# A change to a kernel

A Trainium2 kernel in Tile for eight cores. Each change is traced through the code before it is run; then its result is given, and at the end why.

## The inputs

From the reference program:

~~~python
kernel_name = 'mk_recurrent_d1_jaxref_r2_1e5ea2'
~~~

The reference program's inputs, by name, type and shape, before any split over the cores:

~~~text
L0_attn_x: bfloat16 [16, 1024, 512]
L0_attn_W_el: bfloat16 [512, 24]
L0_attn_b_el: bfloat16 [24]
L0_attn_W_le: bfloat16 [24, 512]
L0_attn_b_le: bfloat16 [512]
L0_ffn_router_w: bfloat16 [8, 512]
L0_ffn_expert_weights: bfloat16 [8, 512, 512]
~~~

## The kernel

This version passes the check below.

~~~python
import math
import numpy as np
import concourse.bass as bass
import concourse.tile as tile
from concourse import mybir
from concourse.replica_groups import logical_to_physical_core_id, get_dma_mask_from_physical
from concourse.libnrt import PhysicalAddress
BF = mybir.dt.bfloat16
F16 = mybir.dt.float16
F32 = mybir.dt.float32
I32 = mybir.dt.int32
U32 = mybir.dt.uint32
A = mybir.AluOpType
AF = mybir.ActivationFunctionType
X = mybir.AxisListType.X
_GOLAY_A = np.array([[1, 1, 1, 0, 1, 1, 1, 0, 0, 0, 1, 1], [1, 1, 0, 1, 1, 1, 0, 0, 0, 1, 1, 0], [1, 0, 1, 1, 1, 0, 0, 0, 1, 1, 0, 1], [0, 1, 1, 1, 0, 0, 0, 1, 1, 0, 1, 1], [0, 0, 0, 0, 1, 1, 1, 1, 1, 1, 1, 1], [1, 1, 1, 1, 0, 0, 0, 0, 0, 0, 0, 0], [0, 0, 0, 0, 1, 1, 1, 1, 0, 0, 0, 0], [1, 1, 0, 0, 1, 1, 0, 0, 1, 1, 0, 0], [1, 0, 1, 0, 1, 0, 1, 0, 1, 0, 1, 0], [0, 1, 0, 1, 0, 1, 0, 1, 0, 1, 0, 1], [1, 0, 0, 1, 1, 0, 0, 1, 1, 0, 0, 1], [0, 1, 1, 0, 0, 1, 1, 0, 0, 1, 1, 0]], dtype=np.float32)
N0 = 9
ND, T = 1, 16
NT = ND + T
U = 2 * T + 7
LEAD = 8
CHUNKS = [(0, 1), (1, 3), (3, 5), (5, 7), (7, 9), (9, 11), (11, 13), (13, 15), (15, 16), (16, 17)]
EARLY = 4
LANDED = (NT - CHUNKS[EARLY][0]) * 7 * 512
SHARED = 136 * 512
class Region:
    def __init__(self, tile_, start):
        self.tile_, self.top, self.rings = tile_, start, {}
    def tile(self, shape, dt, name, bufs=1):
        if name not in self.rings:
            n = 1
            for k in shape[1:]:
                n *= k
            n = n * (2 if dt in (F32, I32) else 1)
            self.rings[name] = [self.top, n, 0]
            self.top += (n + 31) // 32 * 32 * bufs
            assert self.top <= SHARED, (name, self.top)
        ring = self.rings[name]
        o = ring[0] + ring[2] % bufs * ((ring[1] + 31) // 32 * 32)
        ring[2] += 1
        ap = self.tile_[:, o:o + ring[1]]
        if dt != BF:
            ap = ap.bitcast(dt)
        if len(shape) == 2:
            return ap
        names = "abcd"[:len(shape) - 1]
        return ap.rearrange("p (" + " ".join(names) + ") -> p " + " ".join(names), **dict(zip(names, shape[1:])))
def input_shard_spec():
    return {}
def _tables():
    n = np.arange(512)
    basis = np.zeros((512, 512))
    f = np.zeros(512)
    row = 0
    for k in range(257):
        s = math.sqrt((1.0 if k in (0, 256) else 2.0) / 512)
        basis[row] = s * np.cos(2 * np.pi * ((n * k) % 512) / 512)
        f[row] = k / 512.0
        row += 1
        if 0 < k < 256:
            basis[row] = s * np.sin(2 * np.pi * ((n * k) % 512) / 512)
            f[row] = k / 512.0
            row += 1
    assert row == 512
    ka = (f.astype(np.float32) + np.float32(1e-8)).astype(np.float32)
    H = np.concatenate([_GOLAY_A.T, np.eye(12, dtype=np.float32)], axis=1)
    hb = np.zeros((128, 128))
    ob = np.zeros((128, 128))
    for j in range(4):
        hb[32 * j:32 * j + 24, 32 * j:32 * j + 12] = H.T
        ob[32 * j:32 * j + 12, 32 * j:32 * j + 12] = 1.0
    t16 = basis.reshape(4, 128, 512).transpose(1, 0, 2).reshape(128, 2048).astype(np.float16)
    lx = np.log(np.array([2.0, 4.0, 8.0, 16.0, 32.0], dtype=np.float32)).astype(np.float64)
    den = 5 * np.sum(lx * lx) - np.sum(lx) ** 2
    coef = -(5 * lx - np.sum(lx)) / den
    ka4 = ka.reshape(4, 128).T
    p = np.arange(128)
    tok = p[:, None] + 128 * np.arange(16)[None]
    rev8 = np.tile((8.0 - np.arange(8))[None], (128, 1))
    e = 8 * p[:, None] + np.arange(8)[None]
    msk = np.stack([(e < c) * 1.0 for c in (4, 16, 64, 256, 1024)], axis=1)
    mean = msk / np.array([4.0, 16.0, 64.0, 256.0, 1024.0])[None, :, None]
    rowm = ((p[:, None] // 64) == (p[None, :] // 64)) / 512.0
    t32 = np.concatenate([ka4, ka4 * ka4, np.tile(coef[None], (128, 1)), rev8, tok, msk.reshape(128, 40), mean.reshape(128, 40), rowm, np.ones((128, 128))], axis=1).astype(np.float32)
    trim = (p[:, None] < p[None, :]) * 1.0 - 1.0
    iota = np.tile(p[None], (128, 1))
    tb = np.concatenate([np.eye(128), hb, ob, trim, np.ones((128, 128)), iota, iota[:, :64] + 1, (p % 8)[:, None]], axis=1).astype(np.float32)
    return t16, t32, tb
def kernel(tc, ins, outs):
    nc = tc.nc
    v = nc.vector
    x_in = ins["L0_attn_x"][:, :, :].flatten_outer_dims()
    out = outs[0][:, :, :].flatten_outer_dims()
    w_el, b_el = ins["L0_attn_W_el"], ins["L0_attn_b_el"]
    w_le, b_le = ins["L0_attn_W_le"], ins["L0_attn_b_le"]
    w_r, w_e = ins["L0_ffn_router_w"], ins["L0_ffn_expert_weights"]
    t16, t32, tb = _tables()
    d16 = nc.inline_tensor(t16, name="tab16")
    d32 = nc.inline_tensor(t32, name="tab32")
    db = nc.inline_tensor(tb.astype(mybir.dt.np(BF)), name="tabb")
    xscr = nc.dram_tensor("xscr", [T * 128, 512], BF)
    yscr = nc.dram_tensor("yscr", [U * 128, 512], BF)
    early = [nc.dram_tensor(f"land{i}", [8, 128, (t1 - t0) * 512], BF) for i, (t0, t1) in enumerate(CHUNKS[:EARLY])]
    with (
        tc.sbuf_pool(name="one", bufs=1) as one,
        tc.psum_pool(name="pt", bufs=2) as pt,
        tc.psum_pool(name="p1", bufs=1) as p1,
        tc.psum_pool(name="pe", bufs=2) as pe,
        tc.psum_pool(name="ps", bufs=2) as ps,
    ):
        pid = nc.partition_id()
        xd = one.tile([128, 8], BF, name="xd")
        nc.scalar.dma_start(out=xd[:], in_=x_in[0:2, :].rearrange("r (q j) -> (r q) j", j=8))
        tab32 = one.tile([128, 373], F32, name="tab32")
        nc.scalar.dma_start(out=tab32[:], in_=d32[:, :])
        ka, ka2, coef, rev8, tokid = tab32[:, 0:4], tab32[:, 4:8], tab32[:, 8:13], tab32[:, 13:21], tab32[:, 21:37]
        msk, mean1 = (tab32[:, 37 + 40 * i:77 + 40 * i].rearrange("p (a b) -> p a b", b=8) for i in range(2))
        rowm, ones32 = tab32[:, 117:245], tab32[:, 245:373]
        tabb = one.tile([128, 833], BF, name="tabb")
        nc.scalar.dma_start(out=tabb[:], in_=db[:, :])
        ident, hb, ob, trim, ones = (tabb[:, 128 * i:128 * i + 128] for i in range(5))
        iota, iota1, ecol = tabb[:, 640:768], tabb[:, 768:832], tabb[:, 832:833]
        wr = one.tile([8, 512], BF, name="wr")
        nc.scalar.dma_start(out=wr[:], in_=w_r[:, :])
        AT = one.tile([128, 4, 512], F16, name="AT")
        gA = one.tile([128, 4, 512], F16, name="gA")
        PQ = one.tile([128, 2, 2, 256], F16, name="PQ")
        ww = one.tile([128, 3, 2, 24], F16, name="ww")
        wlf = one.tile([128, 4, 512], F16, name="wlf")
        CW = one.tile([128, 4, 32], F16, name="CW")
        W = one.tile([128, 8, 4, 512], BF, name="W")
        both = one.tile([128, SHARED], BF, name="both")
        wel = one.tile([128, 4, 24], BF, name="wel")
        wrT = one.tile([128, 4, 8], BF, name="wrT")
        wle = one.tile([128, 4, 512], BF, name="wle")
        belb = one.tile([128, 1], BF, name="belb")
        bel = one.tile([128, 1], F32, name="bel")
        def land(i, r):
            if i < EARLY:
                return early[i][r]
            t0, t1 = CHUNKS[i]
            o = ((t0 - CHUNKS[EARLY][0]) * 7 + (r - 1) * (t1 - t0)) * 512
            return both[:, o:o + (t1 - t0) * 512]
        def program(m):
            nt = NT if m else N0
            mem = Region(both, 0 if m else LANDED)
            def tl(shape, name, dt=F32):
                return mem.tile(shape, dt, f"{name}_{m}")
            xs, sv = (mem.tile([128, nt, 512], BF, k) for k in ("xs", "sv"))
            xT = mem.tile([128, 4, nt * 128], BF, "xT")
            if m:
                xv = x_in[bass.ds((pid + 6) % 7 * (NT * 128), NT * 128), :].rearrange("(p j) d -> p j d", p=128)
            else:
                xv = x_in[7 * NT * 128:7 * NT * 128 + N0 * 128, :].rearrange("(p j) d -> p j d", p=128)
            cuts = [0, 1, 5, 9, 13, 17] if m else [0, 3, 6, 9]
            groups = list(zip(cuts[:-1], cuts[1:]))
            for i, (t0, t1) in enumerate(groups):
                nc.sync.dma_start(out=xs[:, t0:t1, :], in_=xv[:, t0:t1, :])
            nc.sync.dma_start(out=AT[:], in_=d16[:, :].rearrange("p (c m) -> p c m", c=4))
            for e in range(8):
                nc.sync.dma_start(out=W[:, e], in_=w_e[e].rearrange("(c p) o -> p c o", p=128))
            nc.sync.dma_start(out=wel[:], in_=w_el[:, :].rearrange("(c p) o -> p c o", p=128))
            nc.gpsimd.memset(wle[:], 0.0)
            nc.gpsimd.memset(belb[:], 1.0)
            nc.gpsimd.memset(CW[:], 0.0)
            for j in range(4):
                nc.sync.dma_start(out=wle[32 * j:32 * j + 24, j, :], in_=w_le[:, :])
                nc.sync.dma_start(out=wle[32 * j + 24:32 * j + 25, j, :], in_=b_le[:].rearrange("(o d) -> o d", o=1))
                nc.sync.dma_start(out=belb[32 * j:32 * j + 24, :], in_=b_el[:].rearrange("(d o) -> d o", o=1))
            mhalf = tl([128, 1], "mhalf")
            nc.gpsimd.memset(mhalf[:], -0.5)
            def rstd(rs, var, power):
                nc.gpsimd.tensor_scalar(rs, var, 1e-5, None, op0=A.add)
                nc.gpsimd.tensor_tensor(rs, rs, power, op=A.pow)
            G = nc.gpsimd if m else v
            rs1, dc, sq, ss = tl([128, 1], "rsum"), tl([128, 8], "dc"), tl([128, 8], "sq"), tl([128, 1], "ss")
            v.tensor_reduce(rs1[:], xd[:], axis=X, op=A.add)
            pm = p1.tile([128, 16], F32, name="sm")
            nc.tensor.matmul(pm[:, 0:1], lhsT=rowm, rhs=rs1[:], start=True, stop=True)
            v.tensor_scalar(dc[:], xd[:], pm[:, 0:1], None, op0=A.subtract)
            v.scalar_tensor_tensor(sq[:], dc[:], 1.0, dc[:], op0=A.mult, op1=A.mult, accum_out=ss[:])
            nc.tensor.matmul(pm[:, 1:2], lhsT=rowm, rhs=ss[:], start=True, stop=True)
            rd = tl([128, 1, 1], "rd")
            v.tensor_copy(ss[:], pm[:, 1:2])
            rstd(rd[:, 0, :], ss[:], mhalf[:])
            G.tensor_scalar(dc[:], dc[:], rd[:, 0, :], None, op0=A.mult)
            m5, c5, g5, cnt = tl([128, 5, 8], "m5"), tl([128, 5], "c5"), tl([128, 5, 8], "g5"), tl([128, 5], "cnt")
            dcb = dc[:].unsqueeze(1).to_broadcast([128, 5, 8])
            G.tensor_tensor(m5[:], dcb, mean1, op=A.mult)
            v.tensor_reduce(c5[:], m5[:], axis=X, op=A.add)
            nc.tensor.matmul(pm[:, 2:7], lhsT=ones32, rhs=c5[:], start=True, stop=True)
            v.tensor_tensor(g5[:], dcb, pm[:, 2:7].unsqueeze(2).to_broadcast([128, 5, 8]), op=A.is_gt)
            G.tensor_tensor(g5[:], g5[:], msk, op=A.mult)
            v.tensor_reduce(c5[:], g5[:], axis=X, op=A.add)
            nc.tensor.matmul(pm[:, 8:13], lhsT=ones32, rhs=c5[:], start=True, stop=True)
            v.tensor_scalar_max(cnt[:], pm[:, 8:13], 1.0)
            order, fence = [], {}
            def filter_rows():
                nc.scalar.activation(cnt[:], cnt[:], AF.Ln)
                G.tensor_tensor(cnt[:], cnt[:], coef, op=A.mult)
                D, od, aa, bb = (tl([128, 1], k) for k in ("D", "od", "aa", "bb"))
                v.tensor_reduce(D[:], cnt[:], axis=X, op=A.add)
                G.tensor_scalar(D[:], D[:], 1.0, 2.0, op0=A.max, op1=A.min)
                G.tensor_scalar(od[:], D[:], 0.2, 1.0, op0=A.mult, op1=A.add)
                G.tensor_tensor(od[:], od[:], D[:], op=A.mult)
                G.tensor_scalar(aa[:], D[:], 0.5, 1.0, op0=A.mult, op1=A.add)
                G.tensor_scalar_mul(bb[:], D[:], 0.1)
                th, gk = tl([128, 2, 4], "th"), tl([128, 4], "gk")
                G.tensor_scalar(th[:, 0, :], ka, aa[:], od[:], op0=A.mult, op1=A.add)
                G.tensor_scalar(th[:, 0, :], th[:, 0, :], -1.0, math.pi, op0=A.mult, op1=A.add)
                G.tensor_scalar(th[:, 1, :], ka2, bb[:], od[:], op0=A.mult, op1=A.add)
                G.tensor_tensor(th[:, 1, :], th[:, 1, :], ka, op=A.subtract)
                G.tensor_scalar(th[:, 1, :], th[:, 1, :], -1.0, math.pi / 2, op0=A.mult, op1=A.add)
                sin = nc.scalar.activation(th[:], th[:], AF.Sin)
                order.append(sin.ins)
                G.tensor_tensor(gk[:], th[:, 0, :], th[:, 1, :], op=A.mult)
                for c in range(4):
                    nc.scalar.activation(gA[:, c, :], AT[:, c, :], AF.Copy, scale=gk[:, c:c + 1])
            def build_c():
                nc.gpsimd.tensor_tensor(wlf[:, :, 0:256], wle[:, :, 0:256], wle[:, :, 256:512], op=A.add)
                nc.gpsimd.tensor_tensor(wlf[:, :, 256:512], wle[:, :, 0:256], wle[:, :, 256:512], op=A.subtract)
                nc.gpsimd.tensor_tensor(ww[:, 0], wel[:, 0:2, :], wel[:, 2:4, :], op=A.add)
                nc.gpsimd.tensor_tensor(ww[:, 1], wel[:, 0:2, :], wel[:, 2:4, :], op=A.subtract)
                nc.gpsimd.tensor_tensor(ww[:, 2], wel[:, 2:4, :], wel[:, 0:2, :], op=A.subtract)
                for mc in range(2):
                    pc = ps.tile([128, 512], F32, name="ps")
                    for c in range(4):
                        nc.tensor.matmul(pc[:], lhsT=AT[:, c, mc * 128:(mc + 1) * 128], rhs=gA[:, c, :], start=c == 0, stop=c == 3)
                    half = mem.tile([128, 512], F32, "half")
                    nc.scalar.activation(half, pc[:], AF.Copy, scale=0.5)
                    v.tensor_tensor(PQ[:, 0, mc, :], half[:, 0:256], half[:, 256:512], op=A.add)
                    v.tensor_tensor(PQ[:, 1, mc, :], half[:, 0:256], half[:, 256:512], op=A.subtract)
                pcw = p1.tile([128, 4, 24], F32, name="sm")
                for mc in range(4):
                    o = mc % 2 * 128
                    for q in range(2):
                        for c in range(2):
                            nc.tensor.matmul(pcw[:, mc, :], lhsT=PQ[:, q, c, o:o + 128], rhs=ww[:, q * (1 + mc // 2), c, :], start=q + c == 0, stop=q + c == 2)
                v.tensor_copy(CW[:, :, 0:24], pcw[:])
            pw = pt.tile([128, 4, 8], BF, name="tp")
            for c in range(4):
                nc.tensor.transpose(pw[:, c, :], wr[:, c * 128:(c + 1) * 128], ident[0:8, 0:8])
            v.tensor_copy(wrT[:], pw[:])
            def tsl(t):
                return slice(t * 128, (t + 1) * 128)
            pls = {}
            sts = {}
            def stats(g):
                t0, t1 = groups[g]
                n = t1 - t0
                st, mv, rs = (mem.tile([128, n, k], F32, f"{nm}{m}{n}", 2) for nm, k in (("st", 6), ("mv", 2), ("rs", 1)))
                for j in range(n):
                    v.bn_stats(st[:, j, :], xs[:, t0 + j, :])
                    v.bn_aggr(mv[:, j, :], st[:, j, :])
                    yield
                rstd(rs[:], mv[:, :, 1:2], mhalf[:].unsqueeze(1).to_broadcast([128, n, 1]))
                sts[g] = (mv, rs)
            def ln(g, other=()):
                t0, t1 = groups[g]
                n = t1 - t0
                mv, rs = sts[g]
                other = iter(other)
                xn = mem.tile([128, n, 512], BF, f"xn{m}{n}", 3 if n > 3 else 2)
                key = ("sp" if g and m else g)
                if key not in pls:
                    pls[key] = p1.tile([128, T if key == "sp" else n, 8], F32, name="pl")
                pl, off = pls[key], (ND if key == "sp" else t0)
                for j in range(n):
                    t = t0 + j
                    next(other, None)
                    v.tensor_scalar(xn[:, j, :], xs[:, t, :], mv[:, j, 0:1], rs[:, j, :], op0=A.subtract, op1=A.mult)
                    tp = pt.tile([128, 4, 128], BF, name="tp")
                    for c in range(4):
                        nc.tensor.transpose(tp[:, c, :], xn[:, j, c * 128:(c + 1) * 128], ident)
                    nc.scalar.copy(xT[:, :, tsl(t)], tp[:])
                    for c in range(4):
                        logit = nc.tensor.matmul(pl[:, t - off, :], lhsT=xT[:, c, tsl(t)], rhs=wrT[:, c, :], start=c == 0, stop=c == 3)
                fence["ln"] = logit.ins
                for _ in other:
                    pass
                if key == "sp":
                    nc.scalar.dma_start(out=xscr[(t0 - ND) * 128:(t1 - ND) * 128, :].rearrange("(j p) d -> p j d", p=128), in_=xn[:])
            def top2(pl, n, tag):
                def t_(shape, name, dt=F32):
                    return tl(shape, name + tag, dt)
                def bc(ap):
                    return ap.unsqueeze(2).to_broadcast([128, n, 8])
                mx, d = t_([128, n], "mx"), t_([128, n, 8], "d")
                v.tensor_reduce(mx[:], pl[:], axis=X, op=A.max)
                v.tensor_tensor(d[:], pl[:], bc(mx[:]), op=A.subtract)
                ky, km = t_([128, n, 8], "ky"), t_([128, n], "km")
                OH = t_([128, 2, n, 8], "OH", BF)
                rv = rev8.unsqueeze(1).to_broadcast([128, n, 8])
                v.scalar_tensor_tensor(ky[:], d[:], 0.0, rv, op0=A.is_equal, op1=A.mult)
                v.tensor_reduce(km[:], ky[:], axis=X, op=A.max)
                v.tensor_tensor(OH[:, 0], ky[:], bc(km[:]), op=A.is_equal)
                d2, m2, kz, kn = t_([128, n, 8], "dd"), t_([128, n], "m2"), t_([128, n, 8], "kz"), t_([128, n], "kn")
                v.scalar_tensor_tensor(d2[:], OH[:, 0], -3e38, d[:], op0=A.mult, op1=A.add)
                v.tensor_reduce(m2[:], d2[:], axis=X, op=A.max)
                v.tensor_tensor(kz[:], d2[:], bc(m2[:]), op=A.is_equal)
                v.tensor_tensor(kz[:], kz[:], rv, op=A.mult)
                v.tensor_reduce(kn[:], kz[:], axis=X, op=A.max)
                v.tensor_tensor(OH[:, 1], kz[:], bc(kn[:]), op=A.is_equal)
                def weights():
                    ex, sm, p0, r1 = t_([128, n, 8], "ex"), t_([128, n], "sm"), t_([128, n], "p0"), t_([128, n], "r1")
                    nc.scalar.activation(ex[:], d[:], AF.Exp)
                    nc.scalar.activation(r1[:], m2[:], AF.Exp)
                    v.tensor_reduce(sm[:], ex[:], axis=X, op=A.add)
                    v.reciprocal(p0[:], sm[:])
                    p1v, tot, w0, bi = t_([128, n], "p1v"), t_([128, n], "tot"), t_([128, n], "w0"), t_([128, n], "bi")
                    v.tensor_tensor(p1v[:], p0[:], r1[:], op=A.mult)
                    v.scalar_tensor_tensor(tot[:], p0[:], 1e-6, p1v[:], op0=A.add, op1=A.add)
                    v.reciprocal(tot[:], tot[:])
                    v.tensor_tensor(w0[:], p0[:], tot[:], op=A.mult)
                    v.tensor_tensor(bi[:], p1v[:], r1[:], op=A.mult)
                    v.tensor_tensor(bi[:], bi[:], p0[:], op=A.add)
                    v.tensor_tensor(bi[:], bi[:], w0[:], op=A.mult)
                    return w0, r1, bi
                return OH, weights
            dw = {}
            def dense_weights(t0, n, key):
                OH, weights = top2(pls[key], n, f"g{key}")
                w0, r1, bi = weights()
                w1, wt = tl([128, n], f"w1g{key}"), tl([128, n, 8], f"wtg{key}")
                tmp = tl([128, n, 8], f"wug{key}")
                v.tensor_tensor(w1[:], w0[:], r1[:], op=A.mult)
                v.tensor_tensor(wt[:], OH[:, 0], w0[:].unsqueeze(2).to_broadcast([128, n, 8]), op=A.mult)
                v.tensor_tensor(tmp[:], OH[:, 1], w1[:].unsqueeze(2).to_broadcast([128, n, 8]), op=A.mult)
                v.tensor_tensor(wt[:], wt[:], tmp[:], op=A.add)
                for j in range(n):
                    dw[t0 + j] = (wt[:, j, :], bi[:, j:j + 1])
            rt = {}
            def route():
                OH, weights = top2(pls["sp"], T, "sp")
                def flat(t):
                    return t[:].rearrange("p a b -> p (a b)")
                ntok = tl([128, 16], "ntok")
                nc.gpsimd.tensor_scalar(ntok[:], tokid, -1.0, None, op0=A.mult)
                reset, onev = tl([128, 8, T], "reset", BF), tl([128, 8 * T], "onev", BF)
                nc.gpsimd.memset(reset[:], 1.0)
                nc.gpsimd.memset(reset[:, :, 0:1], 0.0)
                nc.gpsimd.memset(onev[:], 1.0)
                mk, ce = tl([128, 8, T], "mk", BF), tl([128, 8, T], "ce", BF)
                v.tensor_tensor(mk[:].rearrange("p e t -> p t e"), OH[:, 0], OH[:, 1], op=A.add)
                v.tensor_tensor_scan(flat(ce), flat(reset), flat(mk), 0.0, op0=A.mult, op1=A.add)
                pr = p1.tile([128, 2, 8, T], F32, name="sm")
                pr0, pr1 = (pr[:, i].rearrange("p e t -> p (e t)") for i in range(2))
                nc.tensor.matmul(pr0, lhsT=ones, rhs=flat(ce), start=True, stop=True)
                nc.tensor.matmul(pr1, lhsT=trim, rhs=flat(mk), start=True, stop=False)
                nc.tensor.matmul(pr1, lhsT=ones, rhs=flat(ce), start=False, stop=True)
                tI, OI = tl([128, 8, T], "tI", I32), tl([128, 8, T + 1], "OI", I32)
                nc.gpsimd.memset(OI[:, :, 0:1], 0)
                v.tensor_single_scalar(tI[:], pr[:, 0], 127.0, op=A.add)
                v.tensor_single_scalar(OI[:, :, 1:T + 1], tI[:], 7, op=A.arith_shift_right)
                dO, inc, z = tl([128, T, 8], "dO"), tl([128, T, 8], "inc"), tl([128, T, 8], "z")
                v.tensor_tensor(dO[:].rearrange("p t e -> p e t"), OI[:, :, 1:T + 1], OI[:, :, 0:T], op=A.subtract)
                v.tensor_tensor_scan(flat(inc), onev[:], flat(dO), 0.0, op0=A.mult, op1=A.add)
                zs, cur = tl([128, 8, T], "zs"), tl([128, 8, T], "cur")
                nc.gpsimd.memset(zs[:, :, 0:1], 0.0)
                v.tensor_tensor(zs[:, :, 1:T].rearrange("p e t -> p t e"), dO[:, 0:T - 1, :], inc[:, 0:T - 1, :], op=A.mult)
                v.tensor_tensor_scan(flat(cur), flat(reset), flat(zs), 0.0, op0=A.mult, op1=A.max)
                D1, ng, be = tl([128, 8, T], "D1"), tl([128, 8, T], "ng"), tl([128, 8, T], "be")
                v.scalar_tensor_tensor(D1[:], OI[:, :, 0:T], -128.0, pr[:, 1], op0=A.mult, op1=A.add)
                v.tensor_single_scalar(ng[:], D1[:], 0.0, op=A.is_lt)
                v.scalar_tensor_tensor(be[:], ng[:], 128.0, D1[:], op0=A.mult, op1=A.add)
                def pick(S, src, dst):
                    v.tensor_tensor(S[:], OH[:], src[:].rearrange("p e t -> p t e").unsqueeze(1).to_broadcast([128, 2, T, 8]), op=A.mult)
                    v.tensor_reduce(dst[:], S[:].rearrange("p k t e -> p (k t) e"), axis=X, op=A.add)
                S, bf, af = tl([128, 2, T, 8], "S"), tl([128, 2 * T], "bf"), tl([128, 2 * T], "af")
                pick(S, be, bf)
                gi_, ae = tl([128, 8, T], "gi_"), tl([128, 8, T], "ae")
                v.tensor_tensor(gi_[:].rearrange("p e t -> p t e"), inc[:], dO[:], op=A.subtract)
                v.scalar_tensor_tensor(D1[:], D1[:], 0.0, gi_[:], op0=A.is_ge, op1=A.mult)
                v.scalar_tensor_tensor(ae[:], cur[:], -1.0, ng[:], op0=A.add, op1=A.mult)
                v.tensor_tensor(ae[:], ae[:], D1[:], op=A.add)
                Sa = tl([128, 2, T, 8], "Sa")
                pick(Sa, ae, af)
                Ao = tl([128, 2 * T, U], "Ao", F16)
                v.tensor_tensor(Ao[:], iota[:, 0:U].unsqueeze(1).to_broadcast([128, 2 * T, U]), af[:].unsqueeze(2).to_broadcast([128, 2 * T, U]), op=A.is_equal)
                nbf = tl([128, 2 * T], "nbf")
                v.tensor_scalar_mul(nbf[:], bf[:], -1.0)
                pidx = p1.tile([128, U], F32, name="sm")
                for i in range(2 * T):
                    Bo = mem.tile([128, 128], F16, "Bo", 14)
                    if i % 5 == 4:
                        nc.scalar.activation(Bo[:], iota, AF.Abs, bias=nbf[:, i:i + 1])
                        nc.scalar.activation(Bo[:], Bo[:], AF.Relu, bias=tokid[:, i % T:i % T + 1], scale=ntok[:, i % T:i % T + 1])
                    else:
                        v.tensor_scalar(Bo[:], iota, bf[:, i:i + 1], tokid[:, i % T:i % T + 1], op0=A.is_equal, op1=A.mult)
                    mm = nc.tensor.matmul(pidx[:], lhsT=Bo[:], rhs=Ao[:, i, :], start=i == 0, stop=i == 2 * T - 1)
                fence["route"] = mm.ins
                gi = tl([128, U], "gi", I32)
                last = v.tensor_copy(gi[:], pidx[:])
                zz, zc = tl([128, 8 * T], "zz"), tl([128, 1], "zc")
                v.tensor_tensor(z[:], dO[:], inc[:], op=A.mult)
                v.tensor_tensor(zz[:], flat(z), ident[:, 0:8 * T], op=A.mult)
                v.tensor_reduce(zc[:], zz[:], axis=X, op=A.add)
                ou = tl([128, U], "ou", BF)
                v.tensor_scalar(ou[:], iota1[:, 0:U], zc[:], None, op0=A.is_equal)
                pu = p1.tile([1, U], F32, name="pl")
                nc.tensor.matmul(pu[:], lhsT=ecol, rhs=ou[:], start=True, stop=True)
                ei = one.tile([1, U], I32, name="ei")
                v.tensor_copy(ei[:], pu[:])
                sI = tl([128, 2 * T], "sI", I32)
                v.scalar_tensor_tensor(sI[:], af[:], 128.0, bf[:], op0=A.mult, op1=A.add)
                fence["gi"] = last.ins
                with tc.issue_after(last.ins):
                    w0, r1, bi = weights()
                rt.update(gi=gi, ei=ei, sI=sI, w0=w0, r1=r1, bi=bi)
            cors = {}
            def golay(t0, ng, k):
                n, R = k * 128, 32 * ng
                pb = ps.tile([128, 512], F32, name="ps")
                for g in range(ng):
                    for c in range(4):
                        o = (t0 + g * k) * 128
                        nc.tensor.matmul(pb[32 * g:32 * g + 32, 0:n], lhsT=CW[:, c, :], rhs=xT[:, c, o:o + n], start=c == 0, stop=c == 3, tile_position=(0, 32 * g), skip_group_check=True)
                bits, syn, cor = (tl([128, n], f"{q}{t0}", BF) for q in ("bits", "syn", "cor"))
                v.tensor_scalar(bits[0:R], pb[0:R, 0:n], bel[0:R], 0.0, op0=A.add, op1=A.is_gt)
                pb = ps.tile([128, 512], F32, name="ps")
                nc.tensor.matmul(pb[0:R, 0:n], lhsT=hb[0:R, 0:R], rhs=bits[0:R], start=True, stop=True)
                v.tensor_single_scalar(syn[0:R], pb[0:R, 0:n], 0.5, op=A.is_gt)
                pb = ps.tile([128, 512], F32, name="ps")
                nc.tensor.matmul(pb[0:R, 0:n], lhsT=ob[0:R, 0:R], rhs=syn[0:R], start=True, stop=True)
                v.scalar_tensor_tensor(syn[0:R], pb[0:R, 0:n], 3.5, syn[0:R], op0=A.is_le, op1=A.mult)
                v.tensor_tensor(cor[0:R], bits[0:R], syn[0:R], op=A.not_equal)
                v.tensor_scalar_mul(cor[0:R], cor[0:R], 0.5)
                for i in range(ng * k):
                    cors[t0 + i] = (cor, i // k, i % k, R)
            uvs = {}
            def fold(t):
                uv = uvs[t] = mem.tile([128, 2, 2, 128], F16, "uv", 3)
                for q, op in ((0, A.add), (1, A.subtract)):
                    v.tensor_tensor(uv[:, q], xT[:, 0:2, tsl(t)], xT[:, 2:4, tsl(t)], op=op)
            def filt(t):
                cor, g, j, R = cors[t]
                uv = uvs.pop(t)
                p = ps.tile([128, 512], F32, name="ps")
                for q in range(2):
                    o = p[:, 256 * q:256 * q + 256]
                    for c in range(2):
                        nc.tensor.matmul(o, lhsT=uv[:, q, c, :], rhs=PQ[:, q, c, :], start=c == 0, stop=False)
                    nc.tensor.matmul(o, lhsT=cor[0:R, tsl(j)], rhs=wlf[0:R, g, 256 * q:256 * q + 256], start=False, stop=True)
                sd = mem.tile([128, 512], F16, "sd", 2)
                nc.scalar.copy(sd, p[:])
                v.tensor_tensor(sv[:, t, 0:256], sd[:, 0:256], sd[:, 256:512], op=A.add)
                v.tensor_tensor(sv[:, t, 256:512], sd[:, 0:256], sd[:, 256:512], op=A.subtract)
            def finish(t, arg, bias, scale):
                gg = mem.tile([128, 512], BF, "gg", 3)
                nc.scalar.activation(gg[:], arg, AF.Silu, bias=bias, scale=scale)
                v.tensor_tensor(gg[:], gg[:], sv[:, t, :], op=A.mult)
                v.tensor_tensor(xs[:, t, :], xs[:, t, :], gg[:], op=A.add)
            accs = {}
            def dense_part(t, e):
                wt, bi = dw[t]
                if e == 0:
                    accs[t] = tl([128, 512], f"acc{t}", BF) if m else mem.tile([128, 512], F32, "acc", 2)
                acc = accs[t]
                p = pe.tile([128, 512], F32, name="pe")
                for c in range(4):
                    nc.tensor.matmul(p[:], lhsT=xT[:, c, tsl(t)], rhs=W[:, e, c, :], start=c == 0, stop=c == 3)
                if m:
                    y = acc if e == 0 else mem.tile([128, 512], BF, "yd", 3)
                    nc.scalar.activation(y[:], p[:], AF.Copy, scale=wt[:, e:e + 1])
                    if e:
                        nc.gpsimd.tensor_tensor(acc[:], acc[:], y[:], op=A.add)
                elif e == 0:
                    v.tensor_scalar(acc[:], p[:], wt[:, e:e + 1], None, op0=A.mult)
                else:
                    v.scalar_tensor_tensor(acc[:], p[:], wt[:, e:e + 1], acc[:], op0=A.mult, op1=A.add)
            def dense(t):
                for e in range(8):
                    dense_part(t, e)
            if m == 0:
                for _ in stats(0):
                    pass
                for i, (t0, t1) in enumerate(groups):
                    ln(i, stats(i + 1) if i + 1 < len(groups) else ())
                    if i == 0:
                        filter_rows()
                    dense_weights(t0, t1 - t0, i)
                build_c()
                v.tensor_copy(bel[:], belb[:])
                golay(0, 3, 3)
                for i in range(len(CHUNKS)):
                    cc.wait_inc(cc.sems[i], 3 * 16 + 4 * 8, acquire=[early[i][:, :, :]] if i < EARLY else [land(i, r) for r in range(1, 8)])
                ov = out[0:7 * NT * 128, :].rearrange("(r p j) d -> r p j d", r=7, p=128)
                o0 = out[7 * NT * 128:, :].rearrange("(p j) d -> p j d", p=128)
                for t in range(nt):
                    fold(t)
                    dense(t)
                    filt(t)
                    finish(t, accs[t][:], dw[t][1], 1.0)
                    nc.gpsimd.dma_start(out=o0[:, t, :], in_=xs[:, t, :])
                for i, (t0, t1) in enumerate(CHUNKS):
                    for r in range(1, 8):
                        nc.sync.dma_start(out=ov[r - 1, :, t0:t1, :], in_=land(i, r).rearrange("p (j d) -> p j d", d=512))
                return
            xgt, xgT, ys = {}, {}, {}
            xgs = [mem.tile([128, 512], BF, "xg", 8) for _ in range(8)]
            for _ in range(3):
                wide = mem.tile([128, 4, 512], BF, f"xn{m}4", 3)
                xgs += [wide[:, j, :] for j in range(4)]
            def unit_gather(u):
                xg = xgs[u % len(xgs)]
                nc.gpsimd.indirect_dma_start(out=xg[:], out_offset=None, in_=xscr[:, :], in_offset=bass.IndirectOffsetOnAxis(ap=rt["gi"][:, u:u + 1].bitcast(U32), axis=0))
                xgt[u] = xg
            def unit_T(u):
                tp = pt.tile([128, 4, 128], BF, name="tp")
                xg = xgt.pop(u)
                for c in range(4):
                    nc.tensor.transpose(tp[:, c, :], xg[:, c * 128:(c + 1) * 128], ident)
                xt = mem.tile([128, 4, 128], BF, "xgT", 4)
                (v.tensor_copy if u % 2 else nc.scalar.copy)(xt[:], tp[:])
                xgT[u] = xt
            def unit_M(u):
                xt = xgT.pop(u)
                ev = nc.tensor.value_load(rt["ei"][0:1, u:u + 1], min_val=0, max_val=7)
                p = pe.tile([128, 512], F32, name="pe")
                for c in range(4):
                    nc.tensor.matmul(p[:], lhsT=xt[:, c, :], rhs=W[:, bass.ds(ev, 1), c, :].rearrange("p a o -> p (a o)"), start=c == 0, stop=c == 3)
                y = mem.tile([128, 512], BF, "y", 3)
                nc.scalar.copy(y[:], p[:])
                nc.sync.dma_start(out=yscr[u * 128:(u + 1) * 128, :], in_=y[:])
            def need(t):
                return min(U, 2 * (t - ND) + 9)
            def y_gather(t):
                ys[t] = []
                for k in range(2):
                    y = mem.tile([128, 512], BF, f"y{k}", 6)
                    i = k * T + t - ND
                    nc.gpsimd.indirect_dma_start(out=y[:], out_offset=None, in_=yscr[0:need(t) * 128, :], in_offset=bass.IndirectOffsetOnAxis(ap=rt["sI"][:, i:i + 1].bitcast(U32), axis=0))
                    ys[t].append(y)
            def combine(t):
                y0, y1 = ys.pop(t)
                i = t - ND
                v.scalar_tensor_tensor(y0[:], y1[:], rt["r1"][:, i:i + 1], y0[:], op0=A.mult, op1=A.add)
                finish(t, y0[:], rt["bi"][:, i:i + 1], rt["w0"][:, i:i + 1])
            def send(i):
                t0, t1 = CHUNKS[i]
                for arm in tc.SwitchCoreId([mybir.EngineType.Pool], n=128):
                    rank = arm.logical % 8
                    q0 = logical_to_physical_core_id(arm.logical - rank)
                    pa0 = PhysicalAddress.from_phys(q0)
                    mask = get_dma_mask_from_physical(arm.pa.phys, q0)
                    if rank != 0:
                        done = cc.sems[len(CHUNKS)]
                        cc.remote_dma(land(i, rank), xs[:, t0:t1, :].rearrange("p j d -> p (j d)"), remote_sem=cc.sems[i], pid=pa0.pnc, routing_id=pa0.rid, dma_engine_mask=mask, local_sem=done)
                        if i == len(CHUNKS) - 1:
                            cc.wait_inc(done, len(CHUNKS) * bin(mask).count("1"), acquire_for_writing=[xs], block_collective=True)
                    else:
                        cc.wait_entry_barrier(synchronizes=[])
            todo = {}
            def at(u, f, *a):
                todo.setdefault(u, []).append((f, a))
            for _ in stats(0):
                pass
            ln(0, stats(1))
            for i in range(1, len(groups)):
                ln(i, stats(i + 1) if i + 1 < len(groups) else ())
            route()
            with tc.issue_after(fence["ln"]):
                dense_weights(0, ND, 0)
                dense(0)
                filter_rows()
            with tc.issue_after(fence["gi"]):
                build_c()
            with tc.issue_after(fence["ln"]):
                for t in range(1, ND):
                    dense(t)
            with tc.issue_after(fence["gi"]):
                v.tensor_copy(bel[:], belb[:])
                golay(0, 4, 2)
                golay(8, 3, 3)
                for t in range(4):
                    fold(t)
                    filt(t)
            for u in range(LEAD, U):
                at((u - LEAD) // 2 if u < 28 else 11 + 2 * (u - 28), unit_gather, u)
            for t in range(4, NT):
                at(2 * t + 2, fold, t)
                at(2 * t + 4, filt, t)
            for t in range(ND):
                at(t, lambda t=t: finish(t, accs[t][:], dw[t][1], 1.0))
            when, last = {t: t - 10 for t in range(ND)}, 0
            for t in range(ND, NT):
                last = max(need(t) + 1, last + 1)
                when[t] = last
                at(last, y_gather, t)
                at(last + 5, combine, t)
            for i, (t0, t1) in enumerate(CHUNKS):
                at(max(8, when[t1 - 1] + 7), send, i)
            ET = mybir.EngineType
            lead = 0
            with tc.manual_schedule(engines={ET.PE, ET.Activation, ET.DVE, ET.Pool}):
                for u in range(LEAD):
                    unit_gather(u)
                for u in range(U + 30):
                    while lead < min(U, u + (2 if u < 4 else 3)):
                        unit_T(lead)
                        lead += 1
                    if u < U:
                        unit_M(u)
                    for f, a in todo.get(u, []):
                        f(*a)
        with tc.collective(replica_groups=[list(range(8))], shared_outs=[l[:, :, :] for l in early] + [both[:]], sems=len(CHUNKS) + 1) as cc:
            with tc.If(pid == 0) as c0:
                cc.wait_entry_barrier(synchronizes=[])
                program(0)
            with c0.Else():
                program(1)
~~~

## The check

Each version is built for the chip and then run in the instruction-level simulator with its race detector on. The run must end, and the outputs must be finite and agree with the reference within bounds. A version can fail by a data race, a semaphore race, a deadlock, NaN or inf, wrong values, a read of memory that it has not written, or a refusal by the build. The simulator fills memory that was never written with NaN and refuses most reads of bytes that still belong to an earlier tile. Tile gives a tile its slot at its first write; tiles of one tag take their slots in the order in which the code first writes them, while other ready work may be reordered; a deadlock over slots is found when the kernel is built.

## Change 1, to the kernel above

~~~diff
--- before.py
+++ after.py
@@ -441,15 +441,24 @@
                     for c in range(2):
                         nc.tensor.matmul(o, lhsT=uv[:, q, c, :], rhs=PQ[:, q, c, :], start=c == 0, stop=False)
                     nc.tensor.matmul(o, lhsT=cor[0:R, tsl(j)], rhs=wlf[0:R, g, 256 * q:256 * q + 256], start=False, stop=True)
-                sd = mem.tile([128, 512], F16, "sd", 2)
+                sd = sds[t] = mem.tile([128, 512], F16, "sd", 2)
                 nc.scalar.copy(sd, p[:])
+            sds = {}
+            def unfold(t):
+                sd = sds.pop(t)
                 v.tensor_tensor(sv[:, t, 0:256], sd[:, 0:256], sd[:, 256:512], op=A.add)
                 v.tensor_tensor(sv[:, t, 256:512], sd[:, 0:256], sd[:, 256:512], op=A.subtract)
-            def finish(t, arg, bias, scale):
-                gg = mem.tile([128, 512], BF, "gg", 3)
+            ggs = {}
+            def gate(t, arg, bias, scale):
+                gg = ggs[t] = mem.tile([128, 512], BF, "gg", 3)
                 nc.scalar.activation(gg[:], arg, AF.Silu, bias=bias, scale=scale)
+            def close(t):
+                gg = ggs.pop(t)
                 v.tensor_tensor(gg[:], gg[:], sv[:, t, :], op=A.mult)
                 v.tensor_tensor(xs[:, t, :], xs[:, t, :], gg[:], op=A.add)
+            def finish(t, *a):
+                gate(t, *a)
+                close(t)
             accs = {}
             def dense_part(t, e):
                 wt, bi = dw[t]
@@ -535,7 +544,11 @@
                 y0, y1 = ys.pop(t)
                 i = t - ND
                 v.scalar_tensor_tensor(y0[:], y1[:], rt["r1"][:, i:i + 1], y0[:], op0=A.mult, op1=A.add)
-                finish(t, y0[:], rt["bi"][:, i:i + 1], rt["w0"][:, i:i + 1])
+                y0s[t] = y0
+            y0s = {}
+            def combine_gate(t):
+                i = t - ND
+                gate(t, y0s.pop(t)[:], rt["bi"][:, i:i + 1], rt["w0"][:, i:i + 1])
             def send(i):
                 t0, t1 = CHUNKS[i]
                 for arm in tc.SwitchCoreId([mybir.EngineType.Pool], n=128):
@@ -575,11 +588,13 @@
                 for t in range(4):
                     fold(t)
                     filt(t)
+                    unfold(t)
             for u in range(LEAD, U):
                 at((u - LEAD) // 2 if u < 28 else 11 + 2 * (u - 28), unit_gather, u)
             for t in range(4, NT):
                 at(2 * t + 2, fold, t)
                 at(2 * t + 4, filt, t)
+                at(2 * t + 5, unfold, t)
             for t in range(ND):
                 at(t, lambda t=t: finish(t, accs[t][:], dw[t][1], 1.0))
             when, last = {t: t - 10 for t in range(ND)}, 0
@@ -588,8 +603,10 @@
                 when[t] = last
                 at(last, y_gather, t)
                 at(last + 5, combine, t)
+                at(last + 6, combine_gate, t)
+                at(last + 7, close, t)
             for i, (t0, t1) in enumerate(CHUNKS):
-                at(max(8, when[t1 - 1] + 7), send, i)
+                at(max(8, when[t1 - 1] + 8), send, i)
             ET = mybir.EngineType
             lead = 0
             with tc.manual_schedule(engines={ET.PE, ET.Activation, ET.DVE, ET.Pool}):
~~~

### Trace

1. The hunks, in order.
   - Hunk 1a: `filt(t)` stores its `sd` in `sds[t]` and now ends after `nc.scalar.copy(sd, p[:])`. The two `v.tensor_tensor(sv[:, t, ...])` writes move to a new `unfold(t)`. Buffers: ring `sd` (2 slots), `sv`.
   - Hunk 1b: `finish` is split into `gate(t)` (the Silu into `gg`, ring of 3) and `close(t)` (times `sv`, add into `xs`). `finish` calls both.
   - Hunk 2: `combine` stops at `y0` and stores it in `y0s`; `combine_gate` is new.
   - Hunk 3: the prologue of four tokens gains `unfold(t)`; the schedule gains `at(2 * t + 5, unfold, t)`.
   - Hunk 4: `combine_gate` at `last + 6`, `close` at `last + 7`, and `send` moves from `+ 7` to `+ 8`.
   No PSUM bank, semaphore, shape or ring size changes.

2. Names. `sds`, `ggs` and `y0s` are bound in their enclosing function after the functions that use them are defined, but before any call: `filt` is first called far below `sds = {}`, and `y0s = {}` comes before the schedule runs. Both `program(0)` and `program(1)` pass through the first two bindings, since they stand above `if m == 0`. Python raises no name error.

3. Does ring `sd` hold in `program(1)`? Prologue: `fold`, `filt`, `unfold` for t = 0..3 in turn, so slot 0, 1, 0, 1, each read before its next write. Scheduled: t = 4 has `filt` at 12 and `unfold` at 13; t = 5 has 14 and 15; t = 16 has 36 and 37. At most one `sd` is outstanding against two slots. Tile tracks the accesses within the tile `both`, so the semaphores between ScalarE's write and VectorE's read are generated. This place is sound.

4. Is `sv[t]` written before `close(t)` in `program(1)`? `need(1)` = 9, so `when[1]` = 10; `need(2)` = 11, giving 12; in general `when[t]` = 2t + 8, and for t = 16 `need` = min(39, 39), giving 40. `close` is at 2t + 15, `unfold` at 2t + 5. For t = 1 to 3 the write is in the prologue. For t = 0, `finish` is at 0 and `sv[0]` also comes from the prologue. Each read follows its write in the emission order.

5. Can `gg` or `y0` be overwritten early? `combine_gate` runs at 2t + 14 and `close` one trip later; the next `combine_gate` is two trips on, so at most one `gg` is pending out of three slots. `y0` is gathered at 2t + 8 and last read at 2t + 14; its slot returns with token t + 6, gathered at 2t + 20. Free by then.

6. Does `send` see a finished `xs`? For chunk (15, 16), `when[15]` = 38, so `close(15)` is at 45 and `send` at 46. The last is `close(16)` at 47 and `send` at 48, within the loop's `U + 30` = 69 trips. Chunk 0 has `max(8, -2)` = 8 against `finish(0)` at 0. Chunk 1 is (1, 3): `when[2]` = 12, `close(2)` at 19, `send` at 20. The extra trip in `send` matches the extra trip in `close`, and the wait totals are untouched: ten sends still increment `done`.

7. The other user of `filt` is core 0. Its loop reads:
   `fold(t)`, `dense(t)`, `filt(t)`, `finish(t, accs[t][:], dw[t][1], 1.0)`, then `nc.gpsimd.dma_start(out=o0[:, t, :], in_=xs[:, t, :])`.
   Is there an `unfold(t)` between `filt` and `finish` here? Hunk 1 adds nine lines, and hunk 2's header goes from 535 to 544, again nine, so nothing between them, where this loop stands, was altered. The loop has no `unfold`. `finish` calls `gate` then `close`, and neither calls `unfold`.

8. Run it at t = 0 on core 0. `filt(0)` fills `p` and copies it to `sd` slot 0, kept in `sds[0]`. `finish(0)` writes `gg` with Silu, then `close(0)` runs `v.tensor_tensor(gg[:], gg[:], sv[:, t, :], op=A.mult)`, reading `sv[:, 0, :]`. The writers of `sv` in the new text are the two lines of `unfold` alone. Trips 4 and 8 are the same; `sds` ends with nine entries that are never popped.

9. Could anything else have written those bytes? `mem = Region(both, LANDED)` on core 0. `LANDED` = (17 - 7) * 7 * 512 = 35840. `xs` takes 9 * 512 = 4608 elements, 35840 to 40448; `sv` takes 40448 to 45056. The landed chunks from `land(i, r)` end, for chunk (16, 17) and r = 7, at (9 * 7 + 6 + 1) * 512 = 35840. No remote write reaches `sv`. A Region never gives the same elements to two names, so `xT` and later names start at 45056. `both` has no memset. Peers' `program(1)` writes its own cores' SBUF. The bytes of `sv` on core 0 are therefore never written.

10. Consequence: the multiply reads NaN fill, `gg` turns NaN, `xs[:, 0, :]` turns NaN, and the store to `o0` carries it to the output rows of core 0. The first fault is the read itself; the NaN follows from it. The tile `both` has other writers, so a build-time refusal for a tile without a writer has no ground in the printed lines.

11. Remaining place: operand rules. The moved instructions keep their engines and operands: VectorE over two SBUF float16 halves starting at partition 0, ScalarE Silu from SBUF. No new operand kind appears.

12. Weighing: the worker path is consistent in rings, order and sends. Core 0 lost its only writer of `sv`, on every schedule, from the first token. The forecast is a read of never-written memory in `close(0)` on core 0, with NaN as its visible effect, which makes E the nearest alternative label.

Verdict before the run: it reads memory that it has not written, or goes out of bounds (chance of passing: 2 in 100).

### Result

The version read memory that it had not written, or went out of bounds.

~~~text
concourse.bass_interp.WorkerFailure: Worker process crashed during simulation: 1 (exit code 1)
Worker 1 raised RuntimeError: Attempt to read data for sbuf tensor both_131 (id: 17) accessed memory that's uninitialized
~~~

## Trying a fix

Steps 7 to 9 found it: core 0 never calls `unfold(t)`, so `close` reads unwritten `sv`, bytes of the tile `both` that the message calls `both_131`. Its 1 numbers a worker process and its 17 is a tensor id; neither is read here as a core or token.

~~~diff
--- before.py
+++ after.py
@@ -500,4 +500,5 @@
                     dense(t)
                     filt(t)
+                    unfold(t)
                     finish(t, accs[t][:], dw[t][1], 1.0)
                     nc.gpsimd.dma_start(out=o0[:, t, :], in_=xs[:, t, :])
~~~

Each of core 0's 9 tokens again writes both halves of `sv[:, t, :]` before `close(t)` reads them, and `sds` empties at every trip, within the two `sd` slots. No space, semaphore or send is added. The split schedule of the other cores keeps its order: `unfold` at 2t + 5, `close` at 2t + 15. The remaining risk is a second fault on those cores. Chance of passing: 90 in 100.

The patched version passed the check.

The run confirms that one `unfold(t)` per token on core 0 removes the refused read; the patched version was not run on a chip. It cures the fault and gives up no part of the change: the workers keep their split, and core 0 writes `sv` just before `finish`, as before. An `unfold(t)` call at the end of `filt` under `if m == 0` would do as well.

## Why change 1 failed

The deciding rule is that in the simulator a `tensor_tensor` may not read memory never written; it comes from the check. Before the change the two writes of `sv` stood inside `filt(t)`, which both programs call before `finish`, so no caller could leave them out. By the code a chip would be harmed too: core 0 would gate its nine output tiles with leftover SBUF contents (not run).

The trace in hindsight. Steps 7 to 9 decided it: no `unfold` in the loop of `program(0)`, `close(0)` reading `sv`, and the layout, which recounts.

Step 2 is false in "after the functions that use them are defined": `ggs = {}` stands before both `gate` and `close`, and `sds = {}` and `y0s = {}` stand before `unfold` and `combine_gate`. Its conclusion holds, since every binding precedes the first call.

Step 6 is false in "The extra trip in `send` matches the extra trip in `close`": the two `tensor_tensor` lines now in `close` ran at `last + 5` before the change and run at `last + 7` now, two trips later, while `send` moved by one. Its conclusion holds, since `send` at `+ 8` still comes after `close` at `+ 7`.

Step 9 is false in "`both` has no memset": `mhalf` is a slice of `both` handed out by the Region, and `nc.gpsimd.memset(mhalf[:], -0.5)` writes it. Its sentence that the peers write their own cores' SBUF is incomplete, since `send` in `program(1)` also writes the landing slices of core 0. Neither touches 40448 to 45056, because `mhalf` comes after `xT` and the landing slices end at 35840, so the conclusion of step 9 stands.

Step 7 rested on the hunk headers for the unprinted text, and its nine-line count is right. The NaN chain in step 10 was not run; the simulator stopped at the read. The patched version leaves the worker path of steps 3 to 6 as the change made it, and it passed the check.

To carry over. When a write is moved out of a shared helper into a new one, list every caller of the old helper, in each branch of the program, and check that the new helper runs there before the first read.
